# A change to a kernel

A Trainium2 kernel in raw Bass. Each change is traced through the code before it is run; then its result is given, and at the end why.

## The inputs

From the reference program:

~~~python
kernel_name = 'mk_adaln_ffn_d1_seqx_r4_86e2f0'
_drawn_inputs = setup_inputs
def setup_inputs(seed: int=0):
    np.random.seed(seed)
    _w = jnp.asarray
    def _rec_inputs():
        import jax
        import jax.numpy as jnp
        _rk = jax.random.key(seed)
        x = -7.109e-05 + 0.9999 * jax.random.normal(jax.random.fold_in(_rk, 1), (8, 256, 1024), jnp.float32)
        _lenS = 256 - jax.random.randint(jax.random.fold_in(_rk, 7), (8,), 0, max(1, 256 // 4) + 1, jnp.int32)
        _lenS2 = 256 - jax.random.randint(jax.random.fold_in(_rk, 8), (8,), 0, max(1, 256 // 4) + 1, jnp.int32)
        itok_B_0_15 = jax.random.randint(jax.random.fold_in(_rk, 11), (8,), 0, 16, jnp.int32)
        return (x, itok_B_0_15)
    x, itok_B_0_15 = _rec_inputs()
    def _L0_cond_setup():
        import jax, jax.numpy as jnp
        import numpy as np
        MAX_LORAS = 16
        IN, OUT = (1024, 1024)
        B, S = (8, 512)
        key = jax.random.key(seed)
        k1, k2, k3 = jax.random.split(key, 3)
        x = jax.random.normal(k1, (B, S, IN), dtype=jnp.float32)
        adapter_ids = jax.random.randint(k2, (B,), 0, MAX_LORAS)
        weight = jax.random.normal(k3, (MAX_LORAS, OUT, IN), dtype=jnp.float32) * 0.02
        return {'x': x, 'adapter_ids': adapter_ids, 'weight': weight}
    _L0_cond_all = _L0_cond_setup()
    _L0_cond_in = {k: v for k, v in _L0_cond_all.items() if k in ('weight',)}
    del _L0_cond_all
    def _L0_ffn_setup():
        import jax, jax.numpy as jnp
        import numpy as np
        B, L, H, Dh, M = (4, 512, 16, 64, 256)
        D = H * Dh
        key = jax.random.key(seed)
        kx, ku, kd, kp = jax.random.split(key, 4)
        x = jax.random.normal(kx, (B, L, D), dtype=jnp.float32)
        up = jax.random.normal(ku, (H, Dh, M), dtype=jnp.float32)
        down = jax.random.normal(kd, (H, M, Dh), dtype=jnp.float32)
        perm = jax.random.permutation(kp, D)
        return {'x': x, 'up': up, 'down': down, 'perm': perm}
    _L0_ffn_all = _L0_ffn_setup()
    _L0_ffn_in = {k: v for k, v in _L0_ffn_all.items() if k in ('up', 'down', 'perm')}
    del _L0_ffn_all
    return {'x': x, 'itok_B_0_15': itok_B_0_15, 'L0_cond_weight': _L0_cond_in['weight'], 'L0_ffn_up': _L0_ffn_in['up'], 'L0_ffn_down': _L0_ffn_in['down'], 'L0_ffn_perm': _L0_ffn_in['perm']}
def setup_inputs(seed=0):
    import zlib
    import numpy as np
    out = dict(_drawn_inputs(seed))
    spreads = {}
    factors = {}
    for name, (base, spread) in spreads.items():
        noise = np.random.default_rng([zlib.crc32(name.encode()), seed]).standard_normal(out[name].shape)
        drawn = base * np.exp(spread * noise) if base else spread * noise
        out[name] = jnp.asarray(drawn.astype(out[name].dtype))
    for name, factor in factors.items():
        out[name] = (out[name] * factor).astype(out[name].dtype)
    return out
~~~

## The kernel

This version passes the check below.

~~~python
from contextlib import ExitStack
import numpy as np
import concourse.bass as bass
from concourse import mybir
F32 = mybir.dt.float32
F32R = mybir.dt.float32r
I32 = mybir.dt.int32
ALU = mybir.AluOpType
ACT = mybir.ActivationFunctionType
P = 128
B, S, D = 8, 256, 1024
NW = 16
H, DH, M = 16, 64, 256
KT = D // P
OU = 256
OT = OU // P
LPB = D // OU
BC = 2
CH = B // BC
TOK = BC * S
LU = BC * LPB
FU = H // 2
MT = M // P
HALF = KT // 2
NL = B * LPB
NF = CH * FU
FIRST = [(0, 1), (1, 3), (3, 5), (5, KT)]
PIECES = len(FIRST)
X_BY_ACT = 3
X_AHEAD = 2
WARM = 4
WRAW, WS, XS = 4, 2, 2
YS, TG, SS, HS, XR = 4, 6, 2, 4, 9
PAIR, LEAD = 2, 6
L_GROUPS = NL // PAIR
PAIRS = NF // PAIR
GROUPS = PAIRS + LEAD + 1
UP_GROUPS = (4, 5)
UP_HEADS = FU // len(UP_GROUPS)
UP_AFTER, DOWN_AFTER = 7, 9
LATE = NF // 2
LATE_BLOCKS = {7: (0, 1), 8: (2, 3), 9: (4, 5, 6, 7)}
SPLIT_BLOCKS = (FU - 2, FU - 1)
def build(nc, x_cols, x_rows, x_late, w, up, down, perm, ids, out_rows, out_late):
    y_rows = nc.dram_tensor("y_rows", [CH * D, TOK], F32, kind="Internal").ap()
    ctx = ExitStack()
    with ctx:
        def sb(name, shape, dt):
            return ctx.enter_context(nc.sbuf_tensor(name, shape, dt))
        def pb(name, shape):
            return ctx.enter_context(nc.psum_tensor(name, shape, F32))
        def sem(name):
            return ctx.enter_context(nc.semaphore(name))
        table = sb("table", [P, 1], F32)
        idx = sb("idx", [P, CH, FU], I32)
        idx_late = sb("idx_late", [P, 2, FU], I32)
        w_raw = sb("w_raw", [P, WRAW, KT, OU], F32)
        w_hi = sb("w_hi", [P, WS, KT, OU], F32R)
        w_lo = sb("w_lo", [P, WS, KT, OU], F32R)
        x_raw = sb("x_raw", [P, KT, S], F32)
        x_pair = sb("x_pair", [P, XS, KT, 2, S], F32R)
        x_hi, x_lo = x_pair[:, :, :, 0, :], x_pair[:, :, :, 1, :]
        up_hi = sb("up_hi", [P, FU, M], F32R)
        up_lo = sb("up_lo", [P, FU, M], F32R)
        down_sb = sb("down_sb", [P, H, MT, DH], F32)
        y_out = sb("y_out", [P, YS, OT, S], F32)
        t_raw = sb("t_raw", [P, TG, TOK], F32)
        t_hi = sb("t_hi", [P, SS, TOK], F32R)
        t_lo = sb("t_lo", [P, SS, TOK], F32R)
        hidden = sb("hidden", [P, HS, MT, 2, TOK], F32)
        rows = sb("rows", [P, XR, TOK], F32)
        ones = rows[:, 0, :]
        late_rows = w_raw.rearrange("p w k o -> p (w k o)").rearrange("p (f t) -> p f t", t=2 * TOK)
        up_raw = hidden[:, 0, :, :, :].rearrange("p m h t -> p (m h t)").rearrange("p (f m) -> p f m", f=FU)
        ps = [pb(f"ps{i}", [P, 2, TOK]) for i in range(4)]
        perm_in = sem("perm_in")
        first_w_in = [[sem(f"first_w_in{g}_{n}") for n in range(PIECES)] for g in range(PAIR)]
        first_x_in = [sem(f"first_x_in{n}") for n in range(PIECES)]
        w_in = [sem(f"w_in{i}") for i in range(WRAW)]
        x_in = sem("x_in")
        up_in = sem("up_in")
        down_in = sem("down_in")
        y_parked = [sem(f"y_parked{i}") for i in range(YS)]
        t_in = [sem(f"t_in{i}") for i in range(TG)]
        rows_in = [sem(f"rows_in{i}") for i in range(XR)]
        late_rows_in = [sem(f"late_rows_in{i}") for i in range(FU)]
        out_written = [sem(f"out_written{i}") for i in range(XR)]
        late_out_written = sem("late_out_written")
        ones_set = sem("ones_set")
        first_w_hi = [sem(f"first_w_hi{g}") for g in range(PAIR)]
        first_w_lo = [sem(f"first_w_lo{g}") for g in range(PAIR)]
        first_x_hi = sem("first_x_hi")
        first_x_lo = sem("first_x_lo")
        idx_ready = sem("idx_ready")
        w_hi_done = sem("w_hi_done")
        w_lo_done = sem("w_lo_done")
        x_hi_done = sem("x_hi_done")
        x_lo_done = sem("x_lo_done")
        up_hi_done = sem("up_hi_done")
        up_lo_done = sem("up_lo_done")
        lora_done = sem("lora_done")
        y_summed = sem("y_summed")
        t_hi_done = sem("t_hi_done")
        t_lo_done = sem("t_lo_done")
        up_done = sem("up_done")
        gelu_done = sem("gelu_done")
        down_done = sem("down_done")
        added = sem("added")
        block = ctx.enter_context(nc.Block(no_gpsimd_drain=True))
        def late_half(f):
            return slice(f // FU % 2 * TOK, (f // FU % 2 + 1) * TOK)
        def row_place(f):
            return late_rows[:, f % FU, late_half(f)] if f >= LATE else rows[:, f % XR, :]
        def lora_of(j):
            return range(PAIR * j, PAIR * (j + 1)) if j < L_GROUPS else range(0)
        def up_of(j):
            return range(PAIR * (j - LEAD), PAIR * (j - LEAD + 1)) if 0 <= j - LEAD < PAIRS else range(0)
        def down_of(j):
            return range(PAIR * (j - LEAD - 1), PAIR * (j - LEAD)) if 0 <= j - LEAD - 1 < PAIRS else range(0)
        def up_banks(f, m):
            j = f // PAIR + LEAD
            return ps[2 * ((j + f) % 2) + m]
        def down_bank(f):
            j = f // PAIR + LEAD + 1
            return ps[2 * (j % 2)][:, f % 2, :]
        def y_bank(g, o):
            j = g // PAIR
            pair = g % PAIR if j == LEAD + 1 else 1 - g % PAIR
            return ps[2 * ((j + 1) % 2) + pair][:, o, :].rearrange("p (c s) -> p c s", c=2)
        def split_ahead(j):
            return L_GROUPS - 1 <= j and j + 1 - LEAD < PAIRS
        def w_landed(g):
            return 16 * (g // WRAW + (g % WRAW > 1))
        @block.sync
        def _(sp):
            def adapter_of(b):
                return sp.value_load(ids[0:1, b:b + 1], min_val=0, max_val=NW - 1)
            def w_rows(adapter, i, k):
                return w[bass.ds(adapter * LPB + i, 1), :, k, :].rearrange("a p k o -> (a p) k o")
            def load_w(g, adapter):
                if WRAW <= g < WRAW + PAIR:
                    sp.wait_ge(first_w_lo[g - WRAW], PIECES)
                elif g >= WRAW + PAIR:
                    sp.wait_ge(w_lo_done, 2 * (g - WRAW - PAIR + 1))
                sp.dma_start(w_raw[:, g % WRAW, :, :], w_rows(adapter, g % LPB, slice(0, KT))).then_inc(w_in[g % WRAW], 16)
            def load_x(b):
                if b == 1:
                    sp.wait_ge(first_x_lo, PIECES)
                else:
                    sp.wait_ge(x_lo_done, b - 1)
                sp.dma_start(x_raw[:, :, :], x_cols[b, :, :, :]).then_inc(x_in, 16)
            adapter = adapter_of(0)
            def load_first_w(g, n):
                k = slice(*FIRST[n])
                sp.dma_start(w_raw[:, g, k, :], w_rows(adapter, g, k)).then_inc(first_w_in[g][n], 16)
            for n in range(PIECES):
                load_first_w(0, n)
                if n + 1 >= X_BY_ACT and n + 1 < PIECES:
                    k = slice(*FIRST[n + 1])
                    sp.dma_start(x_raw[:, k, :], x_cols[0, :, k, :]).then_inc(first_x_in[n + 1], 16)
                if n > 0:
                    load_first_w(1, n - 1)
            load_first_w(1, PIECES - 1)
            for g in range(2, NL):
                if g % LPB == 0:
                    adapter = adapter_of(g // LPB)
                load_w(g, adapter)
                if g % LPB == 3 and g // LPB + 1 < B:
                    load_x(g // LPB + 1)
                if g == UP_AFTER:
                    sp.dma_start(up_raw[:, :, :], up).then_inc(up_in, 16)
                if g == DOWN_AFTER:
                    sp.dma_start(down_sb[:, :, :, :], down).then_inc(down_in, 16)
        @block.gpsimd
        def _(pool):
            pool.dma_start(idx[:, 0, :], perm).then_inc(perm_in, 16)
            pool.wait_ge(perm_in, 16)
            for chunk in range(1, CH):
                nc.gpsimd.tensor_scalar(idx[:, chunk, :], idx[:, 0, :], D * chunk, None, ALU.add).then_inc(idx_ready, 1)
            for half in range(2):
                nc.gpsimd.tensor_scalar(idx_late[:, half, :], idx[:, 0, :], 2, half, ALU.mult, ALU.add).then_inc(idx_ready, 1)
            pool.wait_ge(idx_ready, CH - 1 + 2)
            def rows_of(f):
                return bass.IndirectOffsetOnAxis(ap=idx[:, f // FU, f % FU:f % FU + 1], axis=0)
            def gather_t(f):
                chunk = f // FU
                if f % FU == 0:
                    for s in range(YS):
                        pool.wait_ge(y_parked[s], 16 * (LU // YS) * (chunk + 1))
                if f >= TG:
                    pool.wait_ge(t_lo_done, f - TG + 1)
                nc.gpsimd.indirect_dma_start(t_raw[:, f % TG, :], None, y_rows[0:D * (chunk + 1), :],
                                             rows_of(f)).then_inc(t_in[f % TG], 16)
            def gather_rows(f):
                if f >= XR:
                    pool.wait_ge(out_written[f % XR], 16 * (f // XR))
                nc.gpsimd.indirect_dma_start(row_place(f), None, x_rows, rows_of(f)).then_inc(rows_in[f % XR], 16)
            def block_rows(b):
                return bass.IndirectOffsetOnAxis(ap=idx[:, 0, b:b + 1], axis=0)
            def gather_late_rows(b):
                g = NL - WRAW + b // 2
                pool.wait_ge(w_lo_done, 2 * (g - PAIR + 1))
                nc.gpsimd.indirect_dma_start(late_rows[:, b, :], None, x_late, block_rows(b)).then_inc(late_rows_in[b], 16)
            def scatter(f):
                pool.wait_ge(added, f + 1)
                nc.gpsimd.indirect_dma_start(out_rows, rows_of(f), row_place(f), None).then_inc(out_written[f % XR], 16)
            def scatter_late(f):
                if f % FU in SPLIT_BLOCKS or f >= NF - FU:
                    pool.wait_ge(added, f + 1)
                if f % FU in SPLIT_BLOCKS:
                    half = bass.IndirectOffsetOnAxis(ap=idx_late[:, f // FU % 2, f % FU:f % FU + 1], axis=0)
                    nc.gpsimd.indirect_dma_start(out_late.rearrange("d (h t) -> (d h) t", h=2), half, row_place(f),
                                                 None).then_inc(late_out_written, 16)
                elif f >= NF - FU:
                    nc.gpsimd.indirect_dma_start(out_late, block_rows(f % FU), late_rows[:, f % FU, :],
                                                 None).then_inc(late_out_written, 16)
            for p in range(-2, PAIRS + 2):
                for f in (2 * p + 4, 2 * p + 5):
                    if f < NF:
                        gather_t(f)
                for f in (2 * p - 4, 2 * p - 3):
                    if 0 <= f < LATE:
                        scatter(f)
                    elif f >= LATE:
                        scatter_late(f)
                for f in (2 * p + 3, 2 * p + 4):
                    if 0 <= f < LATE:
                        gather_rows(f)
                for b in LATE_BLOCKS.get(p, ()):
                    gather_late_rows(b)
            for s in range(XR):
                pool.wait_ge(out_written[s], 16 * ((LATE - 1 - s) // XR + 1))
            pool.wait_ge(late_out_written, 16 * (FU + len(SPLIT_BLOCKS)))
        @block.scalar
        def _(act):
            def w_high(g):
                act.wait_ge(w_in[g % WRAW], w_landed(g))
                act.wait_ge(lora_done, OT * (g - WS + 1))
                for n in range(2):
                    k = slice(n * HALF, (n + 1) * HALF)
                    nc.scalar.activation(w_hi[:, g % WS, k, :], w_raw[:, g % WRAW, k, :], ACT.Copy).then_inc(w_hi_done, 1)
            def x_high(b):
                act.wait_ge(x_in, 16 * b)
                if b >= XS:
                    act.wait_ge(lora_done, OT * LPB * (b - XS + 1))
                nc.scalar.activation(x_hi[:, b % XS, :, :], x_raw[:, :, :], ACT.Copy).then_inc(x_hi_done, 1)
            def up_high(n):
                f = slice(n * UP_HEADS, (n + 1) * UP_HEADS)
                act.wait_ge(up_in, 16)
                nc.scalar.activation(up_hi[:, f, :], up_raw[:, f, :], ACT.Copy).then_inc(up_hi_done, 1)
            def y_park(g):
                row = (g // LU) * D + (g % LPB) * OU
                tok = (g // LPB % BC) * S
                act.wait_ge(y_summed, OT * (g + 1))
                act.dma_start(y_rows[row:row + OU, tok:tok + S].rearrange("(o p) s -> p o s", o=OT),
                              y_out[:, g % YS, :, :]).then_inc(y_parked[g % YS], 16)
            def t_high(f):
                act.wait_ge(t_in[f % TG], 16 * (f // TG + 1))
                if f >= SS:
                    act.wait_ge(up_done, MT * (f - SS + 1))
                nc.scalar.activation(t_hi[:, f % SS, :], t_raw[:, f % TG, :], ACT.Copy).then_inc(t_hi_done, 1)
            def gelu(f):
                if f == 0:
                    act.wait_ge(up_lo_done, len(UP_GROUPS))
                if f >= HS:
                    act.wait_ge(down_done, f - HS + 1)
                for m in range(MT):
                    act.wait_ge(up_done, MT * f + m + 1)
                    nc.scalar.activation(hidden[:, f % HS, m, :, :], up_banks(f, m)[:, :, :], ACT.Gelu).then_inc(gelu_done, 1)
            for n in range(X_BY_ACT):
                k = slice(*FIRST[n])
                act.dma_start(x_raw[:, k, :], x_cols[0, :, k, :]).then_inc(first_x_in[n], 16)
            def first_x_high(n):
                k = slice(*FIRST[n])
                act.wait_ge(first_x_in[n], 16)
                nc.scalar.activation(x_hi[:, 0, k, :], x_raw[:, k, :], ACT.Copy).then_inc(first_x_hi, 1)
            def first_w_high(g, n):
                k = slice(*FIRST[n])
                act.wait_ge(first_w_in[g][n], 16)
                nc.scalar.activation(w_hi[:, g, k, :], w_raw[:, g, k, :], ACT.Copy).then_inc(first_w_hi[g], 1)
            act.wait_ge(ones_set, 1)
            nc.scalar.activation(table[:, :], ones[:, 0:1], ACT.Gelu)
            for n in range(X_AHEAD):
                first_x_high(n)
            for n in range(PIECES):
                if n >= X_AHEAD:
                    first_x_high(n)
                first_w_high(0, n)
                if n > 0:
                    first_w_high(1, n - 1)
            first_w_high(1, PIECES - 1)
            for j in range(GROUPS):
                if j < L_GROUPS:
                    if PAIR * j % LPB == PAIR and PAIR * j // LPB + 1 < B:
                        x_high(PAIR * j // LPB + 1)
                    for f in up_of(j):
                        t_high(f)
                    if j + 1 < L_GROUPS:
                        w_high(PAIR * (j + 1))
                    y_park(PAIR * j)
                    if j in UP_GROUPS:
                        up_high(UP_GROUPS.index(j))
                    y_park(PAIR * j + 1)
                for f in up_of(j):
                    gelu(f)
                    if split_ahead(j):
                        t_high(f + PAIR)
                if j + 1 < L_GROUPS:
                    w_high(PAIR * (j + 1) + 1)
        @block.vector
        def _(dve):
            def w_low(g):
                for n in range(2):
                    k = slice(n * HALF, (n + 1) * HALF)
                    dve.wait_ge(w_hi_done, 2 * (g - PAIR) + n + 1)
                    nc.vector.tensor_tensor(w_lo[:, g % WS, k, :], w_raw[:, g % WRAW, k, :],
                                            w_hi[:, g % WS, k, :].bitcast(F32), ALU.subtract).then_inc(w_lo_done, 1)
            def x_low(b):
                dve.wait_ge(x_hi_done, b)
                nc.vector.tensor_tensor(x_lo[:, b % XS, :, :], x_raw[:, :, :], x_hi[:, b % XS, :, :].bitcast(F32),
                                        ALU.subtract).then_inc(x_lo_done, 1)
            def up_low(n):
                f = slice(n * UP_HEADS, (n + 1) * UP_HEADS)
                dve.wait_ge(up_hi_done, n + 1)
                nc.vector.tensor_tensor(up_lo[:, f, :], up_raw[:, f, :], up_hi[:, f, :].bitcast(F32),
                                        ALU.subtract).then_inc(up_lo_done, 1)
            def t_low(f):
                dve.wait_ge(t_hi_done, f + 1)
                nc.vector.tensor_tensor(t_lo[:, f % SS, :], t_raw[:, f % TG, :], t_hi[:, f % SS, :].bitcast(F32),
                                        ALU.subtract).then_inc(t_lo_done, 1)
            def y_sum(g):
                if g >= YS:
                    dve.wait_ge(y_parked[g % YS], 16 * (g // YS))
                for o in range(OT):
                    dve.wait_ge(lora_done, OT * g + o + 1)
                    nc.vector.tensor_reduce(y_out[:, g % YS, o, :], y_bank(g, o).rearrange("p c s -> p s c"),
                                            mybir.AxisListType.X, ALU.add).then_inc(y_summed, 1)
            def add_x(f):
                if f >= LATE:
                    dve.wait_ge(late_rows_in[f % FU], 16)
                else:
                    dve.wait_ge(rows_in[f % XR], 16 * (f // XR + 1))
                dve.wait_ge(down_done, f + 1)
                nc.vector.tensor_tensor(row_place(f), down_bank(f), row_place(f), ALU.add).then_inc(added, 1)
            def first_x_low(n):
                k = slice(*FIRST[n])
                dve.wait_ge(first_x_hi, n + 1)
                nc.vector.tensor_tensor(x_lo[:, 0, k, :], x_raw[:, k, :], x_hi[:, 0, k, :].bitcast(F32),
                                        ALU.subtract).then_inc(first_x_lo, 1)
            def first_w_low(g, n):
                k = slice(*FIRST[n])
                dve.wait_ge(first_w_hi[g], n + 1)
                nc.vector.tensor_tensor(w_lo[:, g, k, :], w_raw[:, g, k, :], w_hi[:, g, k, :].bitcast(F32),
                                        ALU.subtract).then_inc(first_w_lo[g], 1)
            nc.vector.memset(ones, 1.0).then_inc(ones_set, 1)
            for n in range(X_AHEAD):
                first_x_low(n)
            for n in range(PIECES):
                if n >= X_AHEAD:
                    first_x_low(n)
                first_w_low(0, n)
                if n > 0:
                    first_w_low(1, n - 1)
            first_w_low(1, PIECES - 1)
            for j in range(GROUPS):
                if j > 0:
                    for f in down_of(j - 1):
                        add_x(f)
                if j < L_GROUPS:
                    if j > 0:
                        w_low(PAIR * j + 1)
                    if PAIR * j % LPB == PAIR and PAIR * j // LPB + 1 < B:
                        x_low(PAIR * j // LPB + 1)
                    for f in up_of(j):
                        t_low(f)
                    y_sum(PAIR * j)
                    if up_of(j):
                        y_sum(PAIR * j + 1)
                    if j + 1 < L_GROUPS:
                        w_low(PAIR * (j + 1))
                    if j in UP_GROUPS:
                        up_low(UP_GROUPS.index(j))
                    if not up_of(j):
                        y_sum(PAIR * j + 1)
                if split_ahead(j):
                    for f in up_of(j):
                        t_low(f + PAIR)
            for f in down_of(GROUPS - 1):
                add_x(f)
        @block.tensor
        def _(pe):
            def warm():
                pe.wait_ge(ones_set, 1)
                for n in range(WARM):
                    nc.tensor.matmul(ps[0][:, 1, :], ones[:, 0:P], ones, start=True, stop=True)
            def first_lora_piece(g, n):
                ks = range(*FIRST[n])
                pe.wait_ge(first_x_lo, n + 1)
                pe.wait_ge(first_w_hi[g], n + 1)
                for o in range(OT):
                    col = slice(o * P, (o + 1) * P)
                    for k in ks:
                        nc.tensor.matmul(y_bank(g, o), w_hi[:, g, k, col], x_pair[:, 0, k, :, :], start=(k == 0), stop=False)
                pe.wait_ge(first_w_lo[g], n + 1)
                for o in range(OT):
                    col = slice(o * P, (o + 1) * P)
                    for k in ks:
                        last = nc.tensor.matmul(y_bank(g, o)[:, 0, :], w_lo[:, g, k, col], x_hi[:, 0, k, :], start=False, stop=(k == KT - 1))
                    if n == PIECES - 1:
                        last.then_inc(lora_done, 1)
            def lora_unit(g):
                b, ws = g // LPB, g % WS
                xs = b % XS
                if g % LPB == 0:
                    pe.wait_ge(x_lo_done, b)
                j = g // PAIR
                if g >= 2 * PAIR:
                    pe.wait_ge(y_summed, OT * PAIR * (j - 1))
                if j == LEAD + 1:
                    pe.wait_ge(gelu_done, g % PAIR + 1)
                elif g % PAIR == 0 and up_of(j - 1):
                    pe.wait_ge(gelu_done, MT * (up_of(j - 1)[0] + 1))
                if g % PAIR == 1 and down_of(j - 1):
                    pe.wait_ge(added, down_of(j - 1)[-1] + 1)
                for o in range(OT):
                    col = slice(o * P, (o + 1) * P)
                    acc = y_bank(g, o)
                    for k in range(KT):
                        if o == 0 and k % HALF == 0:
                            pe.wait_ge(w_lo_done, 2 * (g - PAIR) + k // HALF + 1)
                        nc.tensor.matmul(acc, w_hi[:, ws, k, col], x_pair[:, xs, k, :, :], start=(k == 0), stop=False)
                        last = nc.tensor.matmul(acc[:, 0, :], w_lo[:, ws, k, col], x_hi[:, xs, k, :], start=False, stop=(k == KT - 1))
                    last.then_inc(lora_done, 1)
            def up_unit(f):
                j, ts = f // PAIR + LEAD, f % SS
                if f == 0:
                    pe.wait_ge(up_lo_done, len(UP_GROUPS))
                    pe.wait_ge(y_summed, OT * PAIR * j)
                pe.wait_ge(t_lo_done, f + 1)
                if f % PAIR == 1:
                    if f > 2 * PAIR:
                        pe.wait_ge(added, f - PAIR - 1)
                    if j < L_GROUPS:
                        pe.wait_ge(y_summed, OT * PAIR * (j + 1))
                for m in range(MT):
                    col = slice(m * P, (m + 1) * P)
                    if f % PAIR == 0 and f > 0:
                        pe.wait_ge(gelu_done, MT * (f - 1) + m + 1)
                    if f % PAIR == 1 and f > PAIR:
                        pe.wait_ge(gelu_done, MT * (f - 3) + m + 1)
                    acc = up_banks(f, m)
                    for h in range(2):
                        own = slice(h * DH, (h + 1) * DH)
                        nc.tensor.matmul(acc[:, h, :], up_hi[own, f % FU, col], t_hi[own, ts, :], start=True, stop=False)
                    for h in range(2):
                        own = slice(h * DH, (h + 1) * DH)
                        nc.tensor.matmul(acc[:, h, :], up_hi[own, f % FU, col], t_lo[own, ts, :], start=False, stop=False)
                    for h in range(2):
                        own = slice(h * DH, (h + 1) * DH)
                        last = nc.tensor.matmul(acc[:, h, :], up_lo[own, f % FU, col], t_hi[own, ts, :], start=False, stop=True)
                    last.then_inc(up_done, 1)
            def down_unit(f):
                if f == 0:
                    pe.wait_ge(down_in, 16)
                if f % PAIR == 0:
                    j = f // PAIR + LEAD + 1
                    last_read = MT * up_of(j)[0] + 1 if up_of(j) else MT * NF
                    pe.wait_ge(gelu_done, last_read)
                acc = down_bank(f)
                for m in range(MT):
                    for h in range(2):
                        last = nc.tensor.matmul(acc[h * DH:(h + 1) * DH, :], down_sb[:, 2 * (f % FU) + h, m, :],
                                                hidden[:, f % HS, m, h, :], start=(m == 0), stop=(m == MT - 1))
                last.then_inc(down_done, 1)
            warm()
            for n in range(PIECES):
                first_lora_piece(0, n)
                if n > 0:
                    first_lora_piece(1, n - 1)
            first_lora_piece(1, PIECES - 1)
            for j in range(GROUPS):
                if j > 0:
                    for g in lora_of(j):
                        lora_unit(g)
                for f in up_of(j):
                    up_unit(f)
                for f in down_of(j):
                    down_unit(f)
def kernel(x, itok_B_0_15, L0_cond_weight, L0_ffn_up, L0_ffn_down, L0_ffn_perm):
    import concourse.bacc as bacc
    from concourse.bass_utils import run_bass_kernel_spmd
    x, w = np.asarray(x), np.asarray(L0_cond_weight)
    up, down = np.asarray(L0_ffn_up), np.asarray(L0_ffn_down)
    perm, ids = np.asarray(L0_ffn_perm), np.asarray(itok_B_0_15)
    arrays = {
        "x_cols": x.reshape(B, S, KT, P).transpose(0, 3, 2, 1),
        "x_rows": x.reshape(CH, BC, S, D)[:CH // 2].transpose(0, 3, 1, 2).reshape(CH // 2 * D, TOK),
        "x_late": x.reshape(CH, BC, S, D)[CH // 2:].transpose(3, 0, 1, 2).reshape(D, 2 * TOK),
        "w": w.reshape(NW * LPB, OU, KT, P).transpose(0, 3, 2, 1),
        "up": up.reshape(FU, 2, DH, M).transpose(1, 2, 0, 3).reshape(P, FU, M),
        "down": down.reshape(H, MT, P, DH).transpose(2, 0, 1, 3),
        "perm": perm.reshape(FU, P).T,
        "ids": ids.reshape(1, B),
    }
    arrays = {n: np.ascontiguousarray(a) for n, a in arrays.items()}
    nc = bacc.Bacc("TRN2", target_bir_lowering=False, num_devices=1)
    aps = [nc.dram_tensor(n, a.shape, mybir.dt.from_np(a.dtype), kind="ExternalInput").ap() for n, a in arrays.items()]
    out_rows = nc.dram_tensor("out_rows", [CH // 2 * D, TOK], F32, kind="ExternalOutput").ap()
    out_late = nc.dram_tensor("out_late", [D, 2 * TOK], F32, kind="ExternalOutput").ap()
    build(nc, *aps, out_rows, out_late)
    got = run_bass_kernel_spmd(nc, [arrays], core_ids=[0]).results[0]
    rows = got["out_rows"].reshape(CH // 2, D, BC, S).transpose(0, 2, 3, 1)
    late = got["out_late"].reshape(D, CH // 2, BC, S).transpose(1, 2, 3, 0)
    return np.ascontiguousarray(np.concatenate([rows, late])).reshape(B, S, D)
~~~

## The check

Each version is built for the chip and then run in the instruction-level simulator with its race detector on. The run must end, and the outputs must be finite and agree with the reference within bounds. A version can fail by a data race, a semaphore race, a deadlock, NaN or inf, wrong values, a read of memory that it has not written, or a refusal by the build. The simulator fills memory that was never written with NaN and refuses most reads of bytes that still belong to an earlier tile.

## Change 1, to the kernel above

~~~diff
--- before.py
+++ after.py
@@ -28,6 +28,7 @@
 PIECES = len(FIRST)
 X_BY_ACT = 3
 X_AHEAD = 2
+HALF_PIECE = 2
 WARM = 4
 WRAW, WS, XS = 4, 2, 2
 YS, TG, SS, HS, XR = 4, 6, 2, 4, 9
@@ -98,6 +99,7 @@
         x_lo_done = sem("x_lo_done")
         up_hi_done = sem("up_hi_done")
         up_lo_done = sem("up_lo_done")
+        first_half_done = sem("first_half_done")
         lora_done = sem("lora_done")
         y_summed = sem("y_summed")
         t_hi_done = sem("t_hi_done")
@@ -129,6 +131,8 @@
             return ps[2 * ((j + 1) % 2) + pair][:, o, :].rearrange("p (c s) -> p c s", c=2)
         def split_ahead(j):
             return L_GROUPS - 1 <= j and j + 1 - LEAD < PAIRS
+        def token_parts(f):
+            return (slice(0, S), slice(S, TOK)) if f == NF - 1 else (slice(0, TOK),)
         def w_landed(g):
             return 16 * (g // WRAW + (g % WRAW > 1))
         @block.sync
@@ -233,12 +237,18 @@
             pool.wait_ge(late_out_written, 16 * (FU + len(SPLIT_BLOCKS)))
         @block.scalar
         def _(act):
+            def w_high_half(g, n):
+                act.wait_ge(w_in[g % WRAW], w_landed(g))
+                if g == PAIR and n == 0:
+                    act.wait_ge(first_half_done, 1)
+                else:
+                    act.wait_ge(lora_done, OT * (g - WS + 1))
+                k = slice(n * HALF, (n + 1) * HALF)
+                nc.scalar.activation(w_hi[:, g % WS, k, :], w_raw[:, g % WRAW, k, :], ACT.Copy).then_inc(w_hi_done, 1)
             def w_high(g):
-                act.wait_ge(w_in[g % WRAW], w_landed(g))
-                act.wait_ge(lora_done, OT * (g - WS + 1))
                 for n in range(2):
-                    k = slice(n * HALF, (n + 1) * HALF)
-                    nc.scalar.activation(w_hi[:, g % WS, k, :], w_raw[:, g % WRAW, k, :], ACT.Copy).then_inc(w_hi_done, 1)
+                    if g > PAIR or n == 1:
+                        w_high_half(g, n)
             def x_high(b):
                 act.wait_ge(x_in, 16 * b)
                 if b >= XS:
@@ -267,9 +277,11 @@
                 for m in range(MT):
                     act.wait_ge(up_done, MT * f + m + 1)
                     nc.scalar.activation(hidden[:, f % HS, m, :, :], up_banks(f, m)[:, :, :], ACT.Gelu).then_inc(gelu_done, 1)
-            for n in range(X_BY_ACT):
+            def load_first_x(n):
                 k = slice(*FIRST[n])
                 act.dma_start(x_raw[:, k, :], x_cols[0, :, k, :]).then_inc(first_x_in[n], 16)
+            for n in range(X_AHEAD):
+                load_first_x(n)
             def first_x_high(n):
                 k = slice(*FIRST[n])
                 act.wait_ge(first_x_in[n], 16)
@@ -282,6 +294,9 @@
             nc.scalar.activation(table[:, :], ones[:, 0:1], ACT.Gelu)
             for n in range(X_AHEAD):
                 first_x_high(n)
+                if n == 0:
+                    for later in range(X_AHEAD, X_BY_ACT):
+                        load_first_x(later)
             for n in range(PIECES):
                 if n >= X_AHEAD:
                     first_x_high(n)
@@ -289,6 +304,7 @@
                 if n > 0:
                     first_w_high(1, n - 1)
             first_w_high(1, PIECES - 1)
+            w_high_half(PAIR, 0)
             for j in range(GROUPS):
                 if j < L_GROUPS:
                     if PAIR * j % LPB == PAIR and PAIR * j // LPB + 1 < B:
@@ -309,12 +325,15 @@
                     w_high(PAIR * (j + 1) + 1)
         @block.vector
         def _(dve):
+            def w_low_half(g, n):
+                k = slice(n * HALF, (n + 1) * HALF)
+                dve.wait_ge(w_hi_done, 2 * (g - PAIR) + n + 1)
+                nc.vector.tensor_tensor(w_lo[:, g % WS, k, :], w_raw[:, g % WRAW, k, :],
+                                        w_hi[:, g % WS, k, :].bitcast(F32), ALU.subtract).then_inc(w_lo_done, 1)
             def w_low(g):
                 for n in range(2):
-                    k = slice(n * HALF, (n + 1) * HALF)
-                    dve.wait_ge(w_hi_done, 2 * (g - PAIR) + n + 1)
-                    nc.vector.tensor_tensor(w_lo[:, g % WS, k, :], w_raw[:, g % WRAW, k, :],
-                                            w_hi[:, g % WS, k, :].bitcast(F32), ALU.subtract).then_inc(w_lo_done, 1)
+                    if g > PAIR or n == 1:
+                        w_low_half(g, n)
             def x_low(b):
                 dve.wait_ge(x_hi_done, b)
                 nc.vector.tensor_tensor(x_lo[:, b % XS, :, :], x_raw[:, :, :], x_hi[:, b % XS, :, :].bitcast(F32),
@@ -340,8 +359,10 @@
                     dve.wait_ge(late_rows_in[f % FU], 16)
                 else:
                     dve.wait_ge(rows_in[f % XR], 16 * (f // XR + 1))
-                dve.wait_ge(down_done, f + 1)
-                nc.vector.tensor_tensor(row_place(f), down_bank(f), row_place(f), ALU.add).then_inc(added, 1)
+                for n, tok in enumerate(token_parts(f)):
+                    dve.wait_ge(down_done, f + n + 1)
+                    last = nc.vector.tensor_tensor(row_place(f)[:, tok], down_bank(f)[:, tok], row_place(f)[:, tok], ALU.add)
+                last.then_inc(added, 1)
             def first_x_low(n):
                 k = slice(*FIRST[n])
                 dve.wait_ge(first_x_hi, n + 1)
@@ -362,6 +383,7 @@
                 if n > 0:
                     first_w_low(1, n - 1)
             first_w_low(1, PIECES - 1)
+            w_low_half(PAIR, 0)
             for j in range(GROUPS):
                 if j > 0:
                     for f in down_of(j - 1):
@@ -408,6 +430,8 @@
                         last = nc.tensor.matmul(y_bank(g, o)[:, 0, :], w_lo[:, g, k, col], x_hi[:, 0, k, :], start=False, stop=(k == KT - 1))
                     if n == PIECES - 1:
                         last.then_inc(lora_done, 1)
+                if g == 0 and n == HALF_PIECE:
+                    last.then_inc(first_half_done, 1)
             def lora_unit(g):
                 b, ws = g // LPB, g % WS
                 xs = b % XS
@@ -467,11 +491,12 @@
                     last_read = MT * up_of(j)[0] + 1 if up_of(j) else MT * NF
                     pe.wait_ge(gelu_done, last_read)
                 acc = down_bank(f)
-                for m in range(MT):
-                    for h in range(2):
-                        last = nc.tensor.matmul(acc[h * DH:(h + 1) * DH, :], down_sb[:, 2 * (f % FU) + h, m, :],
-                                                hidden[:, f % HS, m, h, :], start=(m == 0), stop=(m == MT - 1))
-                last.then_inc(down_done, 1)
+                for tok in token_parts(f):
+                    for m in range(MT):
+                        for h in range(2):
+                            last = nc.tensor.matmul(acc[h * DH:(h + 1) * DH, tok], down_sb[:, 2 * (f % FU) + h, m, :],
+                                                    hidden[:, f % HS, m, h, tok], start=(m == 0), stop=(m == MT - 1))
+                    last.then_inc(down_done, 1)
             warm()
             for n in range(PIECES):
                 first_lora_piece(0, n)
~~~

### Trace

1. Hunks in order.
- `HALF_PIECE = 2`: constant, piece FIRST[2] = (3, 5).
- New semaphore `first_half_done`.
- `token_parts(f)`: two slices 0:256 and 256:512 for f = NF-1 = 31, else 0:512.
- ACT `w_high_half`: for g=2, n=0 waits on `first_half_done` instead of `lora_done`; touches `w_hi`, `w_raw`, `w_hi_done`.
- ACT `load_first_x`: pieces 0 and 1 at the start, piece 2 after `first_x_high(0)`; `x_raw`, `first_x_in`.
- ACT `w_high_half(2, 0)` hoisted ahead of the group loop.
- DVE `w_low_half`, and `w_low_half(2, 0)` hoisted; `w_lo`, `w_lo_done`.
- DVE `add_x` split by tokens for f=31; `down_done`, `added`, `down_bank(31)`, `late_rows`.
- PE increments `first_half_done` at g=0, n=2.
- PE `down_unit` split by tokens for f=31; two increments of `down_done`.

2. Hoisted `w_high_half(2, 0)`, read side. It reads `w_raw[:, 2, 0:4, :]` after `act.wait_ge(w_in[2], w_landed(2))`, with w_landed(2) = 16*(0 + 1) = 16. `load_w(2)` has no wait on SP and fills all KT tiles of slot 2, then increments `w_in[2]` by 16. The bytes are written before the read.

3. Write side. The copy writes `w_hi[:, 0, 0:4, :]`. Is slot 0 still being read? PE order: (0,0), (0,1), (1,0), (0,2), (1,1), (0,3), (1,2), (1,3). Slot 0 readers of k 0..3 on PE are pieces (0,0), (0,1), (0,2), covering k 0..4. `last.then_inc(first_half_done, 1)` sits on the last matmul of (0,2), the `w_lo` matmul for o=1, k=4. The Trainium skill, "PSUM — Partial Sum Buffer", states that matmuls start and complete in program order and that an increment on the matmul itself fires at completion. So every read of k 0..3 is done. Piece (0,3) reads k 5..7 only, disjoint from 0:4. DVE readers `first_w_low(0, 0..2)` are covered too: PE passed `pe.wait_ge(first_w_lo[0], 3)` before that matmul. ACT's own earlier writes `first_w_high(0, 0..2)` precede `first_w_hi[0] >= 3`, which PE also waited on. The overwrite is ordered.

4. Does the `last` at (0,2) carry two increments? `lora_done` is attached only for n == 3, so that matmul carries one. `first_half_done` is incremented once and waited once, for 1.

5. Hoisted `w_low_half(2, 0)` writes `w_lo[:, 0, 0:4, :]` after `w_hi_done >= 1`. That increment comes from the copy of step 3, which follows `first_half_done` and `w_in[2]`. The PE reads of `w_lo` slot 0, k 0..3, are therefore complete.

6. Counts of `w_hi_done` and `w_lo_done`. Increments run (2,0), then at j=0 `w_high(2)` gives only (2,1), then `w_high(3)` gives (3,0), (3,1). Values 1, 2, 3, 4 match `2 * (g - PAIR) + n + 1`. On DVE: (2,0) hoisted, `w_low(2)` at j=0 gives (2,1), `w_low(3)` at j=1 gives two. `lora_unit(2)` waits for 1 and 2, `load_w(6)` for 2: unchanged meaning. Half (2,1) writes k 4..7 and still waits `lora_done >= 2`, the end of (0,3). For g=31 both halves run with the same waits as before.

7. Deadlock at the start? ACT's hoisted wait needs PE (0,2), which needs `first_x_lo >= 3`, `first_w_hi[0] >= 3`, `first_w_lo[0] >= 3`; all are produced earlier in the ACT and DVE streams than the hoisted calls. DVE's hoisted wait comes after `first_w_low(1, 3)`, so PE's (1,3) is not starved. No cycle forms.

8. Moved load of x piece 2. `load_first_x(2)` writes `x_raw[:, 3:5, :]`; its neighbours `first_x_high(0)` and `first_x_high(1)` read k 0 and k 1..2, disjoint. `first_x_high(2)` waits `first_x_in[2] >= 16`, and the DMA is issued earlier on the same queue. SP still loads piece 3 since n+1 = 3 >= X_BY_ACT. `load_x(1)` waits `first_x_lo >= 4` before overwriting. Each piece is loaded once.

9. `down_unit` for f < 31: tok = 0:512, same matmuls, one increment. `add_x(f)` waits f+1, one add, one `added`. For f=30 `down_done` reaches 31.

10. `down_unit(31)`, banks. j = 15 + 6 + 1 = 22, so `down_bank(31)` = `ps[0][:, 1, :]`. `ps[0]` is [128, 2, 512] fp32: each index of dim 1 is 2048 bytes per partition, exactly one bank. Columns 0:256 are bytes 0..1023 and columns 256:512 are bytes 1024..2047 of that same bank. Part 0 issues four matmuls (m=0,h=0; m=0,h=1; m=1,h=0; m=1,h=1), covering partitions 0..63 and 64..127, and raises `down_done` to 32. Part 1 then issues four matmuls into columns 256:512 of the same bank and all four quadrants, with no wait in the `for tok` loop, and raises it to 33.

11. Values of part 0 after part 1's `start=True`. The first matmul clears the written bits over the bank and its quadrants, not the data. Part 0's group is finished by then, and part 1 accumulates m=1 onto its own m=0. The stored sums are right.

12. `add_x(31)`. For n=0, `dve.wait_ge(down_done, 32)`, then `tensor_tensor` reads `down_bank(31)[:, 0:256]` on all 128 partitions. Does anything order this read against PE's part 1 writes? The read waits only for part 0. PE's part 1 waits for nothing from DVE: the `gelu_done` wait belongs to even f, and part 0's add carries no increment at all, since `added` is attached only to `last`. `late_rows_in[7] >= 16` was met long before and concerns SBUF. The preceding `add_x(30)` delays DVE in time but gives no edge to part 1. The Trainium skill, "PSUM — Partial Sum Buffer", states that a TensorE write and a VectorE read on the same bank and quadrant collide even at disjoint columns, and that guarding must be by bank and quadrant rather than address. The DVE read of part 0 and the PE writes of part 1 are an unordered pair on one bank.

13. Rest of f=31. For n=1 DVE waits 33, the final count, so no hang. Operands are one PSUM input and one SBUF input, shapes [128, 256], legal on VectorE. `scatter_late(31)` (block 7, split) waits `added >= 32`, raised by the second add only; the first add writes `late_rows[:, 7, 512:768]` without its own increment. It precedes the second on the DVE queue; whether the detector credits its completion to the later increment, the Trainium skill does not say. This would in any case be a data race and come later than step 12. Waits on `down_done` are monotone thresholds on increments from PE alone, so no ambiguous count arises.

14. Weighing. The start-up changes close on `first_half_done` and the unchanged counts. The build has nothing to refuse: one more semaphore, no new space. The first fault is step 12: the read of `ps[0][:, 1, 0:256]` is unordered with matmuls into `ps[0][:, 1, 256:512]`, one bank, all quadrants, and the missing edge holds on every schedule. The forecast is a PSUM bank conflict reported as a data race at the last down unit.

Verdict before the run: it fails with a data race (chance of passing: 10 in 100).

### Result

The version failed with a data race.

~~~text
PsumBankConflict: PSUM bank conflict (core 0): DVE READ(ps0) and the earlier PE WRITE(ps0) both use PSUM bank 1, partitions 0-31, and nothing orders them: the earlier instruction is PE instruction #1543 and engine DVE is only synchronized with PE instructions through #1540.
Prior Instruction I-3652 :  PE Matmult out=[dt.float32@ps0_set+768:[[1024, 64], [1, 256]]] in=[dt.float32@hidden_set+7424:[[8192, 128], [1, 256]], dt.float32@down_sb_set+1856:[[2048, 128], [1, 64]]] start_tensor_calc=False stop_tensor_calc=True tile_size=(128, 64) tile_position=(0, 0) 
Current Instruction I-1832 : DVE TensorTensor wait:S[down_done]>=32 out=[dt.float32@w_raw_set+7680:[[8192, 128], [1, 256]]] in=[dt.float32@ps0_set+512:[[1024, 128], [1, 256]], dt.float32@w_raw_set+7680:[[8192, 128], [1, 256]]] op=AluOpType.add 
~~~

## Trying a fix

Step 12 found this: the DVE read at ps0_set+512, released by `down_done` >= 32, is ordered through PE #1540, while #1543 writes ps0_set+768 in bank 1. Part 1 needs its own bank; `ps[1][:, 1, :]` is free once `gelu_done` reaches `MT * NF`.

~~~diff
--- before.py
+++ after.py
@@ -123,7 +123,7 @@
             j = f // PAIR + LEAD
             return ps[2 * ((j + f) % 2) + m]
-        def down_bank(f):
+        def down_bank(f, n=0):
             j = f // PAIR + LEAD + 1
-            return ps[2 * (j % 2)][:, f % 2, :]
+            return ps[2 * (j % 2) + n][:, f % 2, :]
         def y_bank(g, o):
             j = g // PAIR
@@ -362,5 +362,5 @@
                 for n, tok in enumerate(token_parts(f)):
                     dve.wait_ge(down_done, f + n + 1)
-                    last = nc.vector.tensor_tensor(row_place(f)[:, tok], down_bank(f)[:, tok], row_place(f)[:, tok], ALU.add)
+                    last = nc.vector.tensor_tensor(row_place(f)[:, tok], down_bank(f, n)[:, tok], row_place(f)[:, tok], ALU.add)
                 last.then_inc(added, 1)
             def first_x_low(n):
@@ -491,6 +491,6 @@
                     last_read = MT * up_of(j)[0] + 1 if up_of(j) else MT * NF
                     pe.wait_ge(gelu_done, last_read)
-                acc = down_bank(f)
-                for tok in token_parts(f):
+                for n, tok in enumerate(token_parts(f)):
+                    acc = down_bank(f, n)
                     for m in range(MT):
                         for h in range(2):
~~~

Part 0 stays in `ps[0][:, 1, :]` and part 1 goes to `ps[1][:, 1, :]`, so the early read shares no bank with later matmuls. The last Gelu on `ps[1]` is covered by the wait of `down_unit(30)` for 64. Counts and space are unchanged. The remaining risk is that the first add has no increment of its own before `scatter_late(31)`, though the second follows it on DVE; a pass is likely. Chance of passing: 93 in 100.

The patched version passed the check.

The run passed, so the check accepts part 1 in `ps[1][:, 1, :]` and the single `added` increment behind two adds; the patched version was not run on a chip. The patch cures the fault: writer and reader both take the place from `down_bank(f, n)`. It adds no wait and leaves part 0's add free to overlap part 1's matmuls. No other unit is split by tokens, so no other place needs mending.

## Why change 1 failed

The rule, from the message and the Trainium skill, "PSUM — Partial Sum Buffer", alike: two engines on one bank and quadrant must be ordered, even at disjoint columns. Before the change, the one `down_done` increment of f = 31 followed all four matmuls, so the read came after every write. By that page, overlap on a chip raises `PSUM_COLLISION` and mostly corrupts the read (not run).

The trace in hindsight. Step 12 decided it, on the bank arithmetic of step 10.

Step 13 left open whether `added`, attached only to the second add, also covers the first add's write before `scatter_late(31)`. The patched version keeps that single increment, so the checker accepts it; on a chip this is not run. The start-up changes closed in steps 2 to 8 also stand in the patched version. Step 12's "met long before" about `late_rows_in[7]` gave no reason but holds: `add_x(23)`, earlier on DVE, waits for the same value of the same semaphore.

To carry over. When a matmul output is split by columns so that another engine can read the first part early, work out the PSUM bank and quadrants of each part. If they coincide, the early read needs ordering against the later part's matmuls, although the columns are disjoint.
